# A change to a kernel

A Trainium2 kernel in raw Bass. Each change is traced through the code before it is run; then its result is given, and at the end why.

## The inputs

From the reference program:

~~~python
kernel_name = 'mk_prb_d1_jaxref_r8_4b669b'
~~~

The reference program's inputs, by name, type and shape:

~~~text
L0_attn_x: float32 [16, 512, 128]
L0_attn_W_qkv: float32 [128, 3072]
L0_attn_b_qkv: float32 [3072]
L0_attn_W_out: float32 [1024, 128]
L0_attn_b_out: float32 [128]
L0_ffn_wqkv: float32 [2, 128, 1536]
L0_ffn_q_scale: float32 [2, 64]
L0_ffn_k_scale: float32 [2, 64]
L0_ffn_wo: float32 [2, 512, 128]
L0_ffn_ln_g: float32 [2, 128]
L0_ffn_ln_b: float32 [2, 128]
L0_ffn_w1: float32 [2, 128, 682]
L0_ffn_b1: float32 [2, 682]
L0_ffn_w2: float32 [2, 341, 128]
L0_ffn_b2: float32 [2, 128]
~~~

## The kernel

This version passes the check below. Parts that the changes do not touch are left out, as marked.

~~~python
import numpy as np
from contextlib import ExitStack
import concourse.bass as bass
from concourse import mybir
F32 = mybir.dt.float32
F32R = mybir.dt.float32r
BF16 = mybir.dt.bfloat16
ALU = mybir.AluOpType
ACT = mybir.ActivationFunctionType
AX = mybir.AxisListType
BATCH, SEQ, DIM = 16, 512, 128
P = 128
TILES = SEQ // P
HEAD = 64
HEADS = 16
PAIRS = HEADS * HEAD // P
WINDOW = 64
DEPTH = 2
LHEADS = 8
LPAIRS = LHEADS * HEAD // P
INNER = LHEADS * HEAD
HID = int(DIM * 4 * 2 / 3)
HID_CHUNKS = [(c, min(P, HID - c)) for c in range(0, HID, P)]
BAND = P + WINDOW
QK_SCALE = 8.0
EPS = 1e-5
MASK_ROW = 16000.0
MASK_CAUSAL = -5.0
MASK_BAND = -float(2.0 ** 110)
CAUSAL_AT = [0, 512, 1024, 896]
CAUSAL_USES = [(0, 512, [(0, 0)]), (512, 512, [(1, 0), (3, 384)]), (1024, 256, [(2, 0)])]
MAX_USES = [[(0, 0), (1, P)], [(2, 0)], [(3, 0)]]
A_ROUND = [("a_proj", 1), ("a_st", 0), ("a_ot", -1), ("a_max", 1), ("a_out", -1), ("a_pv", 0, 0),
           ("a_neg", 1), ("a_pv", 0, 1)]
F_ROUND = [("f_st", 0), ("f_max", 1), ("f_ot", -1), ("f_pv", 0, 0), ("f_neg", 1), ("f_pv", 0, 1)]
F_FRONT = [("f_qk", 0), ("f_v", 0), ("f_qk", 1), ("f_qkt", 0), ("f_v", 1), ("f_qk", 2), ("f_v", 2),
           ("f_qkt", 1), ("f_qk", 3), ("f_v", 3), ("f_qkt", 2), ("f_qkt", 3)]
RING = 7
BANKS = {"f_first": 1, "a_proj": 2, "a_v": 1, "a_neg": 1, "a_ot": 1, "f_qk": 2, "f_v": 1, "f_qkt": 2, "f_neg": 1, "f_ot": 1,
         "f_wo": 1, "f_mean": 1, "f_var": 1, "f_rep": 1, "f_gate": 3, "f_up": 1, "f_down": 1, "out": 1, "xt": 1,
         "a_max": 6, "f_max": 4, "a_st": 6, "f_st": 4, "a_pv": 1, "f_pv": 1}
STEPS = {
# ... lines 43 to 71 left out
def rounds(steps, pairs, layer=()):
    return [(step[0], *layer, r + step[1], *step[2:]) for r in range(-1, pairs + 1) for step in steps
            if 0 <= r + step[1] < pairs]
def attention_tasks():
    out = []
    for task in rounds(A_ROUND, PAIRS):
        out.append(task)
        if task[0] == "a_proj" and task[1] % 2 == 0:
            out.append(("a_v", task[1] // 2, 0))
        elif task[0] == "a_max" and task[1] % 2 == 0:
            out.append(("a_v", task[1] // 2, 1))
    return out + [("a_end",)]
def heavy_tasks(l):
    start = [("f_first",)] if l == 0 else [("f_next",)]
    return start + [(kind, l, t) for kind, t in F_FRONT] + rounds(F_ROUND, LPAIRS, (l,)) + [("f_wo", l)]
def tail_tasks(l):
    out = [(kind, l) for kind in ("f_mean", "f_var", "f_rep", "f_gate")]
    return out + [("f_up", l, j) for j in range(len(HID_CHUNKS))] + [("f_down", l)]
def needs(task):
    kind, at = task[0], task[1:]
# ... lines 92 to 124 left out
    def ready(task):
        at = max([done[t][min(k, len(done[t]) - 1)] for t, k in needs(task)], default=0.0)
        for k in range(min(BANKS.get(task[0], 0), 4)):
            at = max(at, slots[(used + k) % RING])
        return at
# ... lines 130 to 133 left out
        task = streams[side][n[side]]
        n[side] += 1
        pe, steps, reads = STEPS[task[0]]
        at = start
# ... lines 138 to 152 left out
SCHEDULE = by_ready_time([[("norm",)] + heavy_tasks(0) + heavy_tasks(1),
                          tail_tasks(0) + tail_tasks(1) + [("out",)],
                          attention_tasks() + [("xt",)]])
def ahead(task):
    return task[0] in ("norm", "xt", "f_first") or (task[0][:2] == "f_" and len(task) > 1 and task[1] == 0)
def in_order(*tasks):
    at = [SCHEDULE.index(task) for task in tasks]
    return at == sorted(at)
# ... lines 161 to 163 left out
def earlier(task, which):
    at = SCHEDULE.index(task)
    for k in range(at - 1, at - 1 - len(SCHEDULE), -1):
        if which(SCHEDULE[k]):
            return SCHEDULE[k], k < 0
    raise ValueError(task)
class Signal:
    def __init__(self, sem, marks):
        self.sem = sem
        self.names = [(task, m) for task in SCHEDULE for m in marks.get(task[0], ())]
        self.at = {n: k + 1 for k, n in enumerate(self.names)}
        self.count = len(self.names)
    def sems(self, task):
        return [(self.sem, sum(n[0] == task for n in self.names))]
    def now(self, i, task, mark):
        return i * self.count + (self.count + self.at[task, mark])
    def before(self, i, task, mark):
        n = i * self.count + self.at[task, mark]
        return max(n, 0) if isinstance(i, int) else n
class Ring:
    def __init__(self, banks, filled, read, marks):
        self.banks, self.filled, self.read = banks, filled, read
        n = len(banks)
        self.use = {}
        self.per_slot = [0] * n
        k = 0
        for task in SCHEDULE:
            for m in marks.get(task[0], ()):
                self.per_slot[k % n] += 1
                self.use[task, m] = (k % n, self.per_slot[k % n])
                k += 1
    def sems(self, task, which):
        return [(which[slot], 1) for (t, _), (slot, _) in self.use.items() if t == task]
    def bank(self, task, mark):
        return self.banks[self.use[task, mark][0]]
    def wait_filled(self, engine, i, task, mark, before=False):
        slot, k = self.use[task, mark]
        per = self.per_slot[slot]
        n = k if before else per + k
        if isinstance(i, int) and i * per + n <= 0:
            return
        engine.wait_ge(self.filled[slot], i * per + n)
    def wait_read(self, engine, i, task, mark, before=False):
        slot, k = self.use[task, mark]
        per = self.per_slot[slot]
        n = k if before else per + k
        if isinstance(i, int) and i * per + n <= 0:
            return
        engine.wait_ge(self.read[slot], i * per + n)
    def wait_all_read(self, engine, i, uses):
        last = {self.use[u][0]: u for u in sorted(uses, key=lambda u: self.use[u][1])}
        for task, mark in last.values():
            self.wait_read(engine, i, task, mark)
    def claim(self, engine, i, task, mark, after=()):
        slot, k = self.use[task, mark]
        last = {slot: k - 1}
        for u in after:
            last[self.use[u][0]] = max(self.use[u][1], last.get(self.use[u][0], 0))
        for other, n in last.items():
            if isinstance(i, int) and (i + 1) * self.per_slot[other] + n == 0:
                continue
            engine.wait_ge(self.read[other], i * self.per_slot[other] + (self.per_slot[other] + n))
        return self.banks[slot]
    def raise_filled(self, ins, task, mark):
        ins.then_inc(self.filled[self.use[task, mark][0]], 1)
    def raise_read(self, ins, task, mark):
        ins.then_inc(self.read[self.use[task, mark][0]], 1)
def before_first(engine, ordered, sems_of, steps):
    counts, reached = {}, {}
    def raise_counts():
        for sem, n in counts.values():
            engine.sem_inc(sem, n)
        counts.clear()
    for task in SCHEDULE:
# ... lines 238 to 249 left out
def rope_tables():
# ... lines 251 to 259 left out
    cos, sin = np.cos(freqs), np.sin(freqs)
    sign = np.concatenate([-np.ones(HEAD // 2), np.ones(HEAD // 2)]).astype(np.float32)[None, :]
    out = np.stack([cos * scale * np.float32(QK_SCALE), sin * sign * scale * np.float32(QK_SCALE),
                    cos / scale, sin * sign / scale])
    return out.astype(np.float32)
def prenorm_attention_and_local_transformer(nc, x, W_qkv, b_qkv, W_out, b_out, wqkv, q_scale, k_scale,
                                            wo, ln_g, ln_b, w1, b1, w2, b2, rope, out):
    ctx = ExitStack()
    with ctx:
        def sb(name, shape, dt=F32):
            return ctx.enter_context(nc.sbuf_tensor(name, shape, dt))
        def sem(name):
            return ctx.enter_context(nc.semaphore(name))
# ... lines 273 to 275 left out
        Lwo = [sb(f"Lwo{l}", [P, LPAIRS, DIM]) for l in range(DEPTH)]
        Lw1 = [[sb(f"Lw1{l}_{s}", [P, 2 * HID], F32R) for s in ("hi", "lo")] for l in range(DEPTH)]
        Lw2 = [sb(f"Lw2{l}", [P, len(HID_CHUNKS), DIM]) for l in range(DEPTH)]
        bqkv = sb("bqkv", [P, 3 * PAIRS])
        bout = sb("bout", [P, 1])
        lng, lnb = sb("lng", [P, DEPTH]), sb("lnb", [P, DEPTH])
        b1s = sb("b1s", [P, DEPTH, 2, len(HID_CHUNKS)])
        b2s = sb("b2s", [P, DEPTH])
        rope_t = sb("rope_t", [P, DEPTH, 4, TILES, HEAD])
        ident = sb("ident", [P, P])
        identb = sb("identb", [P, P], BF16)
        mask_row = sb("mask_row", [P, P], BF16)
        future_q = sb("future_q", [P, P], BF16)
        future_k = sb("future_k", [P, P], BF16)
        band = sb("band", [P, 3, BAND], BF16)
        row_of = sb("row_of", [P, 2, P], BF16)
        later_q = sb("later_q", [P, 2, P], BF16)
        later_k = sb("later_k", [P, 2, P], BF16)
        outside = sb("outside", [P, 2, 3, BAND], BF16)
        ones = sb("ones", [P, P], BF16)
        minus_half = sb("minus_half", [P, LHEADS])
        center = sb("center", [P, P])
        mean_of = sb("mean_of", [P, 2])
        x_res = sb("x_res", [P, TILES, DIM])
        x_rows = sb("x_rows", [P, TILES, DIM])
        xT = [sb(f"xT_{s}", [P, SEQ], F32R) for s in ("hi", "lo")]
        h = sb("h", [P, TILES, DIM])
        hT = [sb(f"hT_{s}", [P, SEQ], F32R) for s in ("hi", "lo")]
        lT = [sb(f"lT_{s}", [P, SEQ], F32R) for s in ("hi", "lo")]
        resid = [sb(f"resid{k}", [P, SEQ + 1]) for k in range(3)]
        yT = sb("yT", [P, SEQ])
        stats = sb("stats", [P, TILES, 6])
# ... lines 308 to 316 left out
        Va = [sb(f"Va{b}", [P, TILES, 4, HEAD + 1]) for b in range(2)]
        neg = [sb(f"neg{b}", [P, TILES, P], BF16) for b in range(2)]
        negT = [sb(f"negT{b}", [P, SEQ], BF16) for b in range(2)]
        probs = [sb(f"probs{b}", [P, 1280]) for b in range(2)]
        Oa = sb("Oa", [P, TILES, P])
# ... lines 322 to 326 left out
        Qfm = sb("Qfm", [P, LPAIRS, SEQ], BF16)
        Kfm = sb("Kfm", [P, LPAIRS, SEQ], BF16)
        Vf = sb("Vf", [P, TILES, LHEADS, HEAD + 1])
        negf = [sb(f"negf{b}", [P, TILES, P], BF16) for b in range(2)]
        negfT = [sb(f"negfT{b}", [P, SEQ], BF16) for b in range(2)]
# ... lines 332 to 347 left out
        GLU = sb("GLU", [P, len(HID_CHUNKS), SEQ])
        banks = [ctx.enter_context(nc.psum_tensor(f"bank{k}", [P, 512], F32)) for k in range(8)]
        psum = Ring(banks[0:RING], [sem(f"bank{k}_filled") for k in range(RING)],
                    [sem(f"bank{k}_read") for k in range(RING)], dict(
            a_proj="qk", a_v="v", a_neg="m", a_ot="o", f_first="h", f_qk="qk", f_v="v", f_qkt="qk", f_neg="m", f_ot="o",
            f_wo="w", f_mean="c", f_var="v", f_rep="r", f_gate=(0, 1, 2), f_up="a", f_down="w", out="t", xt="x",
            a_max=[(u, j) for u in range(3) for j in range(2)], f_max=[(u, j) for u in range(2) for j in range(2)],
            a_st=[(u, j) for u in range(3) for j in range(2)], f_st=[(u, j) for u in range(2) for j in range(2)],
# ... lines 356 to 380 left out
        carried = {engine: sem(f"carried_{engine}") for engine in ("sp", "pool", "dve", "pe", "act")}
# ... lines 382 to 391 left out
        def stage(k):
            src, rows, n, _ = pieces[k]
            to = scratch[0:rows, k % 4, 0:n]
            return to.rearrange("p (c n) -> p c n", c=src.shape[1]) if len(src.shape) == 3 else to
        HALF = [slice(j * HEAD, (j + 1) * HEAD) for j in range(2)]
        LAST_UP = len(HID_CHUNKS) - 1
# ... lines 398 to 401 left out
        def _(sp):
            count = 0
            def param(dst, src):
                nonlocal count
                sp.dma_start(dst, src, allow_slow_non_contiguous=True).then_inc(params, 16)
                count += 16
            param(bqkv[:, :], b_qkv.rearrange("(c p) -> p c", p=P))
# ... lines 409 to 418 left out
                for s, src in enumerate((q_scale, k_scale)):
                    param(scales[:, l, 2 * s, :], src[l:l + 1, :].broadcast_to([P, HEAD]))
                    param(scales[:, l, 2 * s + 1, 0:hh], src[l:l + 1, hh:HEAD].broadcast_to([P, hh]))
                    param(scales[:, l, 2 * s + 1, hh:HEAD], src[l:l + 1, 0:hh].broadcast_to([P, hh]))
                for kind in range(4):
                    param(rope_t[:, l, kind, :, :], rope[kind].rearrange("(t p) d -> p t d", p=P))
            assert count == PARAMS, count
            sp.wait_ge(consts, CONSTS)
            for part in range(2):
                rows = slice(part * HEAD, (part + 1) * HEAD)
                for k in range(2):
                    of = slice(k * HEAD, (k + 1) * HEAD)
                    for dst, src in ((row_of, mask_row), (later_q, future_q), (later_k, future_k)):
                        sp.dma_start(dst[rows, k, :], src[of, :]).then_inc(halved, 16)
                    sp.dma_start(outside[rows, k, :, :], band[of, :, :]).then_inc(halved, 16)
            for k, (src, _, _, _) in enumerate(pieces):
                if k >= 4:
                    sp.wait_ge(split_lo, k - 3)
                sp.dma_start(stage(k), src).then_inc(staged[k % 4], 16)
            sp.dma_start(Wout[:, :, :], W_out.rearrange("(c p) n -> p c n", p=P)).then_inc(whole, 16)
            for l in range(DEPTH):
                sp.dma_start(Lwo[l][:, :, :], wo[l].rearrange("(c p) n -> p c n", p=P)).then_inc(whole, 16)
                for j, (c, n) in enumerate(HID_CHUNKS):
                    sp.dma_start(Lw2[l][0:n, j, :], w2[l, c:c + n, :]).then_inc(whole, 16)
            sp.sem_inc(stored, 16)
            def load(dst, row, done):
                sp.dma_start(dst, x[row].rearrange("a (t p) d -> p (a t) d", p=P)).then_inc(done, 16)
            load(x_res[:, :, :], slice(0, 1), x_loaded)
            sp.wait_ge(norm_ready.sem, norm_ready.now(-1, ("norm",), "n"))
            load(x_res[:, :, :], slice(1, 2), x_loaded)
            def sequence(i, last):
                sp.wait_ge(norm_ready.sem, norm_ready.now(i, ("norm",), "n"))
                sp.sem_inc(carried["sp"], 1)
                if last:
                    sp.sem_inc(x_loaded, 16)
                else:
                    load(x_res[:, :, :], bass.ds(i + 2, 1), x_loaded)
                psum.wait_read(sp, i, ("out",), "t", True)
                sp.sem_inc(carried["sp"], 1)
                load(x_rows[:, :, :], bass.ds(i, 1), x_again)
                psum.wait_read(sp, i, ("out",), "t")
                sp.sem_inc(carried["sp"], 1)
                sp.dma_start(out[bass.ds(i, 1)].rearrange("a (t p) d -> p (a t) d", p=P), out_a).then_inc(stored, 16)
            with sp.Fori(0, BATCH - 2) as i:
                sequence(i, False)
            for i in range(BATCH - 2, BATCH):
                sequence(i, True)
            sp.wait_ge(stored, 16 * BATCH + 16)
        @block.gpsimd
        def _(pool):
            g = nc.gpsimd
            made = [0]
            def const(ins):
                made[0] += 1
                ins.then_inc(consts, 1)
                pool.wait_ge(consts, made[0])
            def select(m, compare, fill, base, pattern, by_row):
                const(g.affine_select(out=m, in_=m, compare_op=compare, fill=fill, base=base, pattern=pattern,
                                      channel_multiplier=by_row))
            const(g.memset(ident[:, :], 0.0))
            select(ident[:, :], ALU.not_equal, 1.0, 0, [[-1, P]], 1)
            const(g.tensor_copy(identb[:, :], ident[:, :]))
            const(g.memset(mask_row[:, :], 0.0))
            select(mask_row[:, :], ALU.not_equal, MASK_ROW, 0, [[-1, P]], 1)
            const(g.memset(future_q[:, :], 0.0))
            select(future_q[:, :], ALU.is_ge, MASK_CAUSAL, 0, [[-1, P]], 1)
            const(g.memset(future_k[:, :], 0.0))
            select(future_k[:, :], ALU.is_ge, MASK_CAUSAL, 0, [[1, P]], -1)
            const(g.memset(band[:, :, :], 0.0))
            const(g.memset(band[:, 0, 0:WINDOW], MASK_BAND))
            select(band[:, :, :], ALU.is_ge, MASK_BAND, 0, [[0, 3], [1, BAND]], -1)
            select(band[:, :, :], ALU.is_ge, MASK_BAND, WINDOW, [[0, 3], [-1, BAND]], 1)
            const(g.memset(ones[:, :], 1.0))
            const(g.memset(minus_half[:, :], -0.5))
            for b in range(2):
                const(g.memset(Va[b][:, :, :, HEAD:HEAD + 1], 1.0))
            const(g.memset(Vf[:, :, :, HEAD:HEAD + 1], 1.0))
            for r in resid:
                const(g.memset(r[:, :], 0.0))
            const(g.memset(center[:, :], -1.0 / DIM))
            select(center[:, :], ALU.not_equal, 1.0 - 1.0 / DIM, 0, [[-1, P]], 1)
            const(g.memset(mean_of[:, :], 1.0 / DIM))
            for b in range(2):
                const(g.memset(neg[b][:, :, :], 0.0))
                const(g.memset(negf[b][:, :, :], 0.0))
                const(g.memset(lprobs[b][:, :, BAND:2 * P], 0.0))
            assert made[0] == CONSTS, made[0]
            def steps(i, tasks):
                for task in tasks:
                    kind = task[0]
                    if kind == "norm":
                        pool.wait_ge(norm_ready.sem, norm_ready.now(i, task, "e"))
                        g.tensor_tensor(rstd[:, :], var_eps[:, :], minus_half[:, 0:TILES], ALU.pow).then_inc(rstd_ready.sem, 1)
                    elif kind == "f_var":
                        psum.wait_read(pool, i, task, "v")
                        g.tensor_tensor(lrstd[:, :], lvar[:, :], minus_half[:, 0:TILES], ALU.pow).then_inc(rstd_ready.sem, 1)
                    elif kind == "f_qk":
                        for s, c in enumerate("qk"):
                            if s == 1:
                                pool.wait_ge(qk_ready.sem, qk_ready.now(i, task, "q"))
                            else:
                                t0, prev = earlier(task, lambda t: t[0] == "f_qk")
                                pool.wait_ge(qk_ready.sem, (qk_ready.before if prev else qk_ready.now)(i, t0, "k"))
                            pool.wait_ge(clip_ready.sem, clip_ready.now(i, task, c))
                            g.tensor_tensor(rnorm[s][:, :], ssc[s][:, :], minus_half[:, :], ALU.pow).then_inc(rnorm_ready.sem, 1)
                            if c == "k":
                                pool.wait_ge(turn_ready.sem, turn_ready.now(i, task, c))
                                g.tensor_tensor(turned, turn_a, turn_b, ALU.add).then_inc(turned_ready[c].sem, 1)
                            pool.wait_ge(rnorm_ready.sem, rnorm_ready.now(i, task, c))
                            pool.wait_ge(turned_ready[c].sem, turned_ready[c].now(i, task, c))
                            if task[2] > 0:
                                psum.wait_filled(pool, i, ("f_qkt", task[1], task[2] - 1), c)
                            g.tensor_tensor(heads(qkn[s]), heads(turned),
                                            rnorm[s][:, :].unsqueeze(2).broadcast_to([P, LHEADS, HEAD]),
                                            ALU.mult).then_inc(qk_ready.sem, 1)
# ... lines 534 to 537 left out
        def _(act):
# ... lines 539 to 543 left out
            act.wait_ge(split_lo, len(pieces))
            def high(i, task, mark, dst, src, func=ACT.Copy, **kw):
                psum.wait_filled(act, i, task, mark[0])
                a.activation(dst, src, func, **kw).then_inc(hi_ready.sem, 1)
            def alone(i, task, mark, dst, src, func=ACT.Copy, **kw):
                psum.wait_filled(act, i, task, mark)
                psum.raise_read(a.activation(dst, src, func, **kw), task, mark)
            def steps(i, tasks):
                for task in tasks:
# ... lines 553 to 606 left out
                    elif kind == "a_ot":
                        p = task[1]
                        t0, prev = earlier(task, lambda t: t[0] == "a_out")
                        act.wait_ge(out_ready.sem, (out_ready.before if prev else out_ready.now)(i, t0, "a"))
                        alone(i, task, "o", OaT[:, :], psum.bank(task, "o")[:, :], ACT.Identity,
                              bias=bqkv[:, 2 * PAIRS + p:2 * PAIRS + p + 1])
                    elif kind == "f_first":
                        psum.wait_read(act, i, ("f_down", 0), "w", True)
                        act.sem_inc(carried["act"], 1)
                        psum.wait_filled(act, i, task, "h")
# ... lines 617 to 624 left out
                    elif kind == "f_next":
                        t0, prev = earlier(task, lambda t: t[0] == "f_v" and t[2] == TILES - 1)
                        psum.wait_filled(act, i, t0, "v", prev)
                        act.sem_inc(carried["act"], 1)
                        psum.wait_read(act, i, ("f_down", 0), "w", True)
                        a.activation(hT[0][:, :], resid[1][:, 0:SEQ], ACT.Copy).then_inc(hi_ready.sem, 1)
                    elif kind == "f_qk":
# ... lines 632 to 686 left out
        def _(dve):
# ... lines 688 to 699 left out
            dve.wait_ge(consts, CONSTS)
            def low(i, task, mark, dst, src, hi):
                dve.wait_ge(hi_ready.sem, hi_ready.now(i, task, mark))
                psum.raise_read(v.tensor_tensor(dst, src, hi.bitcast(F32), ALU.subtract), task, mark)
            def token_norm(i, task, src):
# ... lines 705 to 708 left out
                dve.wait_ge(norm_ready.sem, norm_ready.now(i, task, "s"))
                dve.sem_inc(carried["dve"], 1)
                for t in range(TILES):
                    ins = v.bn_aggr(mv[:, t, :], stats[:, t, :])
                ins.then_inc(norm_ready.sem, 1)
                dve.wait_ge(norm_ready.sem, norm_ready.now(i, task, "a"))
                v.tensor_scalar(var_eps[:, :], mv[:, :, 1], EPS, None, ALU.add).then_inc(norm_ready.sem, 1)
                dve.wait_ge(rstd_ready.sem, rstd_ready.now(i, task, "p"))
                for t in range(TILES):
# ... lines 718 to 720 left out
            def steps(i, tasks):
                for task in tasks:
                    kind = task[0]
                    if kind == "norm":
                        dve.wait_ge(x_loaded, 16 * i + 32)
                        dve.sem_inc(carried["dve"], 1)
                        psum.wait_filled(dve, i, ("xt",), "x", True)
                        dve.sem_inc(carried["dve"], 1)
                        token_norm(i, task, x_res)
                    elif kind == "xt":
                        low(i, task, "x", xT[1][:, :], psum.bank(task, "x")[:, :], xT[0][:, :])
                    elif kind == "a_max":
                        p = task[1]
                        t0, prev = earlier(task, lambda t: t[0] == "a_neg" and t[1] % 2 == p % 2)
                        psum.wait_filled(dve, i, t0, "m", prev)
                        for u, parts in enumerate(MAX_USES):
                            for j in range(2):
                                psum.wait_filled(dve, i, task, (u, j))
                                for t, at in parts:
                                    ins = v.tensor_reduce(neg[p % 2][:, t, j * HEAD:j * HEAD + 1],
                                                          psum.bank(task, (u, j))[:, at:at + (t + 1) * P],
                                                          AX.X, ALU.max, negate=True)
                                psum.raise_read(ins, task, (u, j))
                    elif kind == "f_max":
                        p = task[2]
                        t0, prev = earlier(task, lambda t: t[0] == "f_neg" and t[2] % 2 == p % 2)
                        psum.wait_filled(dve, i, t0, "m", prev)
                        for u in range(2):
                            for j in range(2):
                                psum.wait_filled(dve, i, task, (u, j))
                                psum.raise_read(v.tensor_reduce(
                                    negf[p % 2][:, 2 * u:2 * u + 2, j * HEAD],
                                    psum.bank(task, (u, j))[:, 0:2 * BAND].rearrange("p (t n) -> p t n", t=2),
                                    AX.X, ALU.max, negate=True), task, (u, j))
                    elif kind in ("a_pv", "f_pv"):
                        j = task[-1]
                        rec, dst, ot = (rec_a, Oa, "a_ot") if kind == "a_pv" else (rec_f, Of, "f_ot")
                        bank = tiles_of(psum.bank(task, "v")[:, 0:TILES * (HEAD + 1)])
                        t0, prev = earlier(task, lambda t: t[0] == kind)
                        psum.wait_read(dve, i, t0, "v", prev)
                        psum.wait_filled(dve, i, task, "v")
                        v.reciprocal(rec[:, :], bank[:, :, HEAD]).then_inc(rec_ready.sem, 1)
                        if j == 0:
                            t0, prev = earlier(task, lambda t: t[0] == ot)
                            psum.wait_filled(dve, i, t0, "o", prev)
                        dve.wait_ge(rec_ready.sem, rec_ready.now(i, task, "r"))
                        psum.raise_read(v.tensor_tensor(dst[:, :, j * HEAD:(j + 1) * HEAD], bank[:, :, 0:HEAD],
                                                         rec[:, :].unsqueeze(2).broadcast_to([P, TILES, HEAD]), ALU.mult),
                                         task, "v")
                    elif kind in ("f_first", "f_next"):
                        src = resid[0 if kind == "f_first" else 1][:, 0:SEQ]
                        t0, prev = earlier(task, lambda t: t[0] == "f_v" and t[2] == TILES - 1)
                        psum.wait_filled(dve, i, t0, "v", prev)
                        dve.sem_inc(carried["dve"], 1)
                        dve.wait_ge(hi_ready.sem, hi_ready.now(i, task, "h"))
                        v.tensor_tensor(hT[1][:, :], src, hT[0][:, :].bitcast(F32), ALU.subtract).then_inc(lo_ready.sem, 1)
                    elif kind == "f_qk":
                        _, l, t = task
                        hh = HEAD // 2
                        for s, c in enumerate("qk"):
                            dve.wait_ge(squares_ready.sem, squares_ready.now(i, task, c))
                            src = heads(psum.bank(task, c))
                            def table(term, a, b):
                                return rope_t[:, l, 2 * s + term, t, a:b].unsqueeze(1).broadcast_to([P, LHEADS, b - a])
# ... lines 785 to 793 left out
                            psum.wait_read(dve, i, task, c)
                            v.tensor_scalar(ssc[s][:, :], ss[:, :], 1e-24, None, ALU.max).then_inc(clip_ready.sem, 1)
                            if c == "q":
                                t0, prev = earlier(task, lambda t: t[0] == "f_qk")
                                dve.wait_ge(qk_ready.sem, (qk_ready.before if prev else qk_ready.now)(i, t0, "k"))
                                dve.wait_ge(turn_ready.sem, turn_ready.now(i, task, c))
                                v.tensor_tensor(turned, turn_a, turn_b, ALU.add).then_inc(turned_ready[c].sem, 1)
                    elif kind == "f_wo":
                        l = task[1]
# ... lines 803 to 812 left out
                    elif kind == "f_rep":
# ... lines 814 to 820 left out
                        v.scalar_tensor_tensor(lT[1][:, :], scaled, lnb[:, l:l + 1], lT[0][:, :].bitcast(F32),
                                               ALU.add, ALU.subtract).then_inc(lo_ready.sem, 1)
                    elif kind == "f_up":
                        _, l, j = task
# ... lines 825 to 848 left out
                    elif kind == "a_end":
                        psum.wait_filled(dve, i, ("out",), "t", True)
                        dve.sem_inc(carried["dve"], 1)
                        dve.wait_ge(out_ready.sem, out_ready.now(i, ("a_out", PAIRS - 1), "a"))
                        v.tensor_scalar(aT, out_acc[:, :], bout[:, 0:1], None, ALU.add).then_inc(aT_ready.sem, 1)
                    elif kind == "out":
                        dve.wait_ge(x_again, 16 * i + 16)
# ... lines 856 to 863 left out
        def _(pe):
            mm = nc.tensor.matmul
            pe.wait_ge(consts, CONSTS)
            pe.wait_ge(halved, HALVED)
            pe.wait_ge(whole, WHOLE)
            pe.wait_ge(split_lo, len(pieces))
            def product(dst, left, right, first=True, last=True):
                mm(dst, left[0], right[0], start=first, stop=False)
                mm(dst, left[1], right[0], start=False, stop=False)
                return mm(dst, left[0], right[1], start=False, stop=last)
            def parts(pair, *index):
                return [t[index] for t in pair]
            def transposes(i, task, mark, src, after=()):
                bank = psum.claim(pe, i, task, mark, after)
                for t in range(TILES):
                    ins = nc.tensor.transpose(bank[:, t * P:(t + 1) * P], src(t), ident[:, :])
                psum.raise_filled(ins, task, mark)
            ALLP = slice(0, P)
            def tile(t):
                return slice(t * P, (t + 1) * P)
            def steps(i, tasks):
                for task in tasks:
# ... lines 886 to 889 left out
                    elif kind == "a_proj":
                        p = task[1]
                        if p == 0:
                            pe.wait_ge(hi_ready.sem, hi_ready.before(i, ("xt",), "x"))
                            psum.wait_read(pe, i, ("xt",), "x", True)
                            pe.sem_inc(carried["pe"], 1)
                        for c, m in enumerate("qk"):
                            bank = psum.claim(pe, i, task, m)
                            cols = slice(c * HEADS * HEAD + p * P, c * HEADS * HEAD + (p + 1) * P)
                            psum.raise_filled(product(bank[:, :], parts(Wqkv, ALLP, cols), parts(xT, ALLP)), task, m)
                    elif kind == "a_v":
# ... lines 901 to 903 left out
                        for k in range(2):
                            ins = product(bank[:, k * 2 * P:(k + 1) * 2 * P], parts(xT, ALLP, tile(2 * half + k)),
                                          parts(Wqkv, ALLP, cols))
                        psum.raise_filled(ins, task, "v")
                    elif kind == "a_max":
                        p = task[1]
                        pe.wait_ge(rough_ready.sem, rough_ready.now(i, ("a_proj", p), "k"))
                        Q, K = Qam[p % 2], Kam[p % 2]
                        for u, uses in enumerate(MAX_USES):
                            bank = [psum.claim(pe, i, task, (u, j)) for j in range(2)]
                            for t, at in uses:
                                n = (t + 1) * P
                                end = at + n
                                for j in range(2):
                                    mm(bank[j][:, at:end], Q[HALF[j], tile(t)], K[HALF[j], 0:n], start=True, stop=False)
                                for j in range(2):
                                    mm(bank[j][:, end - P:end], row_of[HALF[j], 0, :], later_q[HALF[j], 0, :],
                                       start=False, stop=False)
                                last = [mm(bank[j][:, end - HEAD:end], row_of[HALF[j], 1, :], later_q[HALF[j], 1, HEAD:P],
                                           start=False, stop=True) for j in range(2)]
                            for j in range(2):
                                psum.raise_filled(last[j], task, (u, j))
                    elif kind == "f_max":
                        _, l, p = task
                        if p == 0:
                            pe.wait_ge(rough_ready.sem, rough_ready.now(i, ("f_qkt", l, TILES - 1), "k"))
                        for u in range(2):
                            bank = [psum.claim(pe, i, task, (u, j)) for j in range(2)]
                            for k in range(2):
                                for j in range(2):
                                    mm(bank[j][:, 0:2 * BAND], row_of[HALF[j], k, :],
                                       outside[HALF[j], k, u:u + 2, :].rearrange("p a n -> p (a n)"),
                                       start=(k == 0), stop=False)
                            for k in range(2):
                                t = 2 * u + k
                                k0 = t * P - WINDOW if t else 0
                                at = k * BAND + (0 if t else WINDOW)
                                last = [mm(bank[j][:, at:(k + 1) * BAND], Qfm[HALF[j], p, tile(t)],
                                           Kfm[HALF[j], p, k0:(t + 1) * P], start=False, stop=(k == 1)) for j in range(2)]
                            for j in range(2):
                                psum.raise_filled(last[j], task, (u, j))
                    elif kind in ("a_neg", "f_neg"):
                        src, other, u = (neg, "a_max", 2) if kind == "a_neg" else (negf, "f_max", 1)
                        bank = psum.claim(pe, i, task, "m", [((other, *task[1:]), (k, 1)) for k in range(u + 1)])[:, :].bitcast(BF16)
                        for t in range(TILES):
                            ins = nc.tensor.transpose(bank[:, tile(t)], src[task[-1] % 2][:, t, :], identb[:, :])
                        psum.raise_filled(ins, task, "m")
                    elif kind == "a_st":
                        p = task[1]
                        after = [(("a_proj", p), "q"), (("a_proj", p), "k"), (("a_neg", p), "m")]
                        for u, (_, _, uses) in enumerate(CAUSAL_USES):
                            bank = [psum.claim(pe, i, task, (u, j), after if u == 0 else []) for j in range(2)]
                            for k, at in uses:
                                end = at + SEQ - k * P
                                queries = slice(k * P, SEQ)
                                for j in range(2):
                                    mm(bank[j][:, at:end], Ka[p % 2][HALF[j], tile(k)], Qa[p % 2][HALF[j], queries],
                                       start=True, stop=False)
                                for j in range(2):
                                    mm(bank[j][:, at:end], ones[HALF[j], :], negT[p % 2][HALF[j], queries],
                                       start=False, stop=False)
                                for j in range(2):
                                    mm(bank[j][:, at:at + HEAD], row_of[HALF[j], 0, :], later_k[HALF[j], 0, 0:HEAD],
                                       start=False, stop=False)
                                last = [mm(bank[j][:, at:at + P], row_of[HALF[j], 1, :], later_k[HALF[j], 1, :],
                                           start=False, stop=True) for j in range(2)]
                            for j in range(2):
                                psum.raise_filled(last[j], task, (u, j))
                    elif kind == "f_st":
                        _, l, p = task
                        after = [(("f_neg", l, p), "m")]
                        if p == 0:
                            after += [(("f_qkt", l, t), m) for t in range(TILES) for m in "qk"]
                        for u in range(2):
                            bank = [psum.claim(pe, i, task, (u, j), after if u == 0 else []) for j in range(2)]
                            for k in range(2):
                                for j in range(2):
                                    mm(bank[j][:, 0:2 * BAND], row_of[HALF[j], k, :],
                                       outside[HALF[j], k, 1:3, :].rearrange("p a n -> p (a n)"), start=(k == 0), stop=False)
                            for k in range(2):
                                t = 2 * u + k
                                n = min(BAND, SEQ - t * P)
                                at = k * BAND
                                queries = slice(t * P, t * P + n)
                                for j in range(2):
                                    mm(bank[j][:, at:at + n], Kf[HALF[j], p, tile(t)], Qf[HALF[j], p, queries],
                                       start=False, stop=False)
                                last = [mm(bank[j][:, at:at + n], ones[HALF[j], :], negfT[p % 2][HALF[j], queries],
                                           start=False, stop=(k == 1)) for j in range(2)]
                            for j in range(2):
                                psum.raise_filled(last[j], task, (u, j))
                    elif kind == "a_pv":
                        p, j = task[1], task[2]
                        bank = psum.claim(pe, i, task, "v", [(("a_v", p // 2, half), "v") for half in range(2)] +
                                          [(("a_st", p), (u, j)) for u in range(3)])
                        for t in range(TILES):
                            for k in range(t + 1):
                                at = CAUSAL_AT[k] + (t - k) * P
                                ins = mm(bank[:, t * (HEAD + 1):(t + 1) * (HEAD + 1)], probs[j][:, at:at + P],
                                         Va[p // 2 % 2][:, k, 2 * (p % 2) + j, :], start=(k == 0), stop=(k == t))
                        psum.raise_filled(ins, task, "v")
                    elif kind == "f_pv":
# ... lines 1006 to 1010 left out
                        for t in range(TILES):
                            to = bank[:, t * (HEAD + 1):(t + 1) * (HEAD + 1)]
                            ins = mm(to, lprobs[j][:, t, 0:P], Vf[:, t, 2 * p + j, :], start=True, stop=(t == 0))
                            if t > 0:
                                ins = mm(to, lprobs[j][:, t - 1, P:2 * P], Vf[:, t - 1, 2 * p + j, :], start=False, stop=True)
                        psum.raise_filled(ins, task, "v")
                    elif kind == "a_ot":
# ... lines 1018 to 1030 left out
                    elif kind == "f_qk":
                        _, l, t = task
                        if t == 0:
                            pe.wait_ge(lo_ready.sem, lo_ready.now(i, ("f_next",) if l else ("f_first",), "h"))
                        for c, m in enumerate("qk"):
                            bank = psum.claim(pe, i, task, m)
# ... lines 1037 to 1082 left out
                    elif kind == "f_down":
                        l = task[1]
                        bank = psum.claim(pe, i, task, "w", [(("f_up", l, LAST_UP), "a")])
                        for j, (c, m) in enumerate(HID_CHUNKS):
                            ins = mm(bank[:, :], Lw2[l][0:m, j, :], GLU[0:m, j, :], start=(j == 0), stop=(j == LAST_UP))
                        psum.raise_filled(ins, task, "w")
                    elif kind == "out":
                        pe.wait_ge(aT_ready.sem, aT_ready.now(i, ("a_end",), "a"))
                        bank = psum.claim(pe, i, task, "t", [(("f_down", DEPTH - 1), "w")])
                        for t in range(TILES):
                            mm(bank[:, tile(t)], aT[:, tile(t)], ident[:, :], start=True, stop=False)
                            ins = mm(bank[:, tile(t)], yT[:, tile(t)], ident[:, :], start=False, stop=True)
                        psum.raise_filled(ins, task, "t")
            before_first(pe, carried["pe"], lambda task: [e for sig in own["pe"] for e in sig.sems(task)] + psum.sems(task, psum.filled),
                         steps)
            with pe.Fori(0, BATCH) as i:
                steps(i, SCHEDULE)
PARAMS = 16 * (5 + DEPTH * (2 * len(HID_CHUNKS) + 6 + 4))
CONSTS = 30
HALVED = 16 * 16
WHOLE = 16 * (1 + DEPTH * (1 + len(HID_CHUNKS)))
_INS = ["L0_attn_x", "L0_attn_W_qkv", "L0_attn_b_qkv", "L0_attn_W_out", "L0_attn_b_out", "L0_ffn_wqkv",
        "L0_ffn_q_scale", "L0_ffn_k_scale", "L0_ffn_wo", "L0_ffn_ln_g", "L0_ffn_ln_b", "L0_ffn_w1", "L0_ffn_b1",
        "L0_ffn_w2", "L0_ffn_b2"]
def kernel(**inputs):
    import numpy as _np
    import concourse.bacc as _bacc
    from concourse import mybir as _mybir
    from concourse.bass_utils import run_bass_kernel_spmd as _run
    nc = _bacc.Bacc("TRN2", target_bir_lowering=False, num_devices=1, dynamic_dma_scratch_size=1024)
    arrays, args = {}, []
    for name in _INS:
        a = _np.ascontiguousarray(inputs[name])
        arrays[f"in_{name}"] = a
        args.append(nc.dram_tensor(f"in_{name}", a.shape, _mybir.dt.from_np(a.dtype), kind="ExternalInput").ap())
    rope = rope_tables()
    arrays["in_rope"] = rope
    args.append(nc.dram_tensor("in_rope", rope.shape, _mybir.dt.float32, kind="ExternalInput").ap())
    out = nc.dram_tensor("out_0", (BATCH, SEQ, DIM), _mybir.dt.float32, kind="ExternalOutput").ap()
# ... lines 1122 to 1125 left out
~~~

## The check

Each version is built for the chip and then run in the instruction-level simulator with its race detector on. The run must end, and the outputs must be finite and agree with the reference within bounds. A version can fail by a data race, a semaphore race, a deadlock, NaN or inf, wrong values, a read of memory that it has not written, or a refusal by the build. The simulator fills memory that was never written with NaN and refuses most reads of bytes that still belong to an earlier tile.

## Change 1, to the kernel above

~~~diff
--- before.py
+++ after.py
@@ -285,14 +285,13 @@
         ident = sb("ident", [P, P])
         identb = sb("identb", [P, P], BF16)
         mask_row = sb("mask_row", [P, P], BF16)
-        future_q = sb("future_q", [P, P], BF16)
         future_k = sb("future_k", [P, P], BF16)
         band = sb("band", [P, 3, BAND], BF16)
         row_of = sb("row_of", [P, 2, P], BF16)
-        later_q = sb("later_q", [P, 2, P], BF16)
+        future = sb("future", [P, SEQ], BF16)
         later_k = sb("later_k", [P, 2, P], BF16)
         outside = sb("outside", [P, 2, 3, BAND], BF16)
-        ones = sb("ones", [P, P], BF16)
+        minus_ones = sb("minus_ones", [P, P], BF16)
         minus_half = sb("minus_half", [P, LHEADS])
         center = sb("center", [P, P])
         mean_of = sb("mean_of", [P, 2])
@@ -428,7 +427,7 @@
                 rows = slice(part * HEAD, (part + 1) * HEAD)
                 for k in range(2):
                     of = slice(k * HEAD, (k + 1) * HEAD)
-                    for dst, src in ((row_of, mask_row), (later_q, future_q), (later_k, future_k)):
+                    for dst, src in ((row_of, mask_row), (later_k, future_k)):
                         sp.dma_start(dst[rows, k, :], src[of, :]).then_inc(halved, 16)
                     sp.dma_start(outside[rows, k, :, :], band[of, :, :]).then_inc(halved, 16)
             for k, (src, _, _, _) in enumerate(pieces):
@@ -480,15 +479,15 @@
             const(g.tensor_copy(identb[:, :], ident[:, :]))
             const(g.memset(mask_row[:, :], 0.0))
             select(mask_row[:, :], ALU.not_equal, MASK_ROW, 0, [[-1, P]], 1)
-            const(g.memset(future_q[:, :], 0.0))
-            select(future_q[:, :], ALU.is_ge, MASK_CAUSAL, 0, [[-1, P]], 1)
+            const(g.memset(future[:, :], 0.0))
+            select(future[:, SEQ - P:SEQ], ALU.is_ge, MASK_ROW * MASK_CAUSAL, 0, [[-1, P]], 1)
             const(g.memset(future_k[:, :], 0.0))
             select(future_k[:, :], ALU.is_ge, MASK_CAUSAL, 0, [[1, P]], -1)
             const(g.memset(band[:, :, :], 0.0))
             const(g.memset(band[:, 0, 0:WINDOW], MASK_BAND))
             select(band[:, :, :], ALU.is_ge, MASK_BAND, 0, [[0, 3], [1, BAND]], -1)
             select(band[:, :, :], ALU.is_ge, MASK_BAND, WINDOW, [[0, 3], [-1, BAND]], 1)
-            const(g.memset(ones[:, :], 1.0))
+            const(g.memset(minus_ones[:, :], -1.0))
             const(g.memset(minus_half[:, :], -0.5))
             for b in range(2):
                 const(g.memset(Va[b][:, :, :, HEAD:HEAD + 1], 1.0))
@@ -733,25 +732,33 @@
                         p = task[1]
                         t0, prev = earlier(task, lambda t: t[0] == "a_neg" and t[1] % 2 == p % 2)
                         psum.wait_filled(dve, i, t0, "m", prev)
+                        dve.sem_inc(carried["dve"], 1)
                         for u, parts in enumerate(MAX_USES):
                             for j in range(2):
                                 psum.wait_filled(dve, i, task, (u, j))
+                                dve.sem_inc(carried["dve"], 1)
                                 for t, at in parts:
-                                    ins = v.tensor_reduce(neg[p % 2][:, t, j * HEAD:j * HEAD + 1],
-                                                          psum.bank(task, (u, j))[:, at:at + (t + 1) * P],
-                                                          AX.X, ALU.max, negate=True)
+                                    n = (t + 1) * P
+                                    ins = v.tensor_tensor_reduce(
+                                        psum.bank(task, (u, j))[:, at:at + n], psum.bank(task, (u, j))[:, at:at + n], future[:, SEQ - n:SEQ],
+                                        1.0, -3.0e38, ALU.add, ALU.max, neg[p % 2][:, t, j * HEAD:j * HEAD + 1])
                                 psum.raise_read(ins, task, (u, j))
                     elif kind == "f_max":
                         p = task[2]
                         t0, prev = earlier(task, lambda t: t[0] == "f_neg" and t[2] % 2 == p % 2)
                         psum.wait_filled(dve, i, t0, "m", prev)
+                        dve.sem_inc(carried["dve"], 1)
                         for u in range(2):
                             for j in range(2):
                                 psum.wait_filled(dve, i, task, (u, j))
-                                psum.raise_read(v.tensor_reduce(
-                                    negf[p % 2][:, 2 * u:2 * u + 2, j * HEAD],
-                                    psum.bank(task, (u, j))[:, 0:2 * BAND].rearrange("p (t n) -> p t n", t=2),
-                                    AX.X, ALU.max, negate=True), task, (u, j))
+                                dve.sem_inc(carried["dve"], 1)
+                                for k in range(2):
+                                    t = 2 * u + k
+                                    ins = v.tensor_tensor_reduce(
+                                        psum.bank(task, (u, j))[:, k * BAND:(k + 1) * BAND], psum.bank(task, (u, j))[:, k * BAND:(k + 1) * BAND],
+                                        band[:, 1 if t else 0, :], 1.0, -3.0e38, ALU.add, ALU.max,
+                                        negf[p % 2][:, t, j * HEAD:j * HEAD + 1])
+                                psum.raise_read(ins, task, (u, j))
                     elif kind in ("a_pv", "f_pv"):
                         j = task[-1]
                         rec, dst, ot = (rec_a, Oa, "a_ot") if kind == "a_pv" else (rec_f, Of, "f_ot")
@@ -914,13 +921,8 @@
                             for t, at in uses:
                                 n = (t + 1) * P
                                 end = at + n
-                                for j in range(2):
-                                    mm(bank[j][:, at:end], Q[HALF[j], tile(t)], K[HALF[j], 0:n], start=True, stop=False)
-                                for j in range(2):
-                                    mm(bank[j][:, end - P:end], row_of[HALF[j], 0, :], later_q[HALF[j], 0, :],
-                                       start=False, stop=False)
-                                last = [mm(bank[j][:, end - HEAD:end], row_of[HALF[j], 1, :], later_q[HALF[j], 1, HEAD:P],
-                                           start=False, stop=True) for j in range(2)]
+                                last = [mm(bank[j][:, at:end], Q[HALF[j], tile(t)], K[HALF[j], 0:n], start=True, stop=True)
+                                        for j in range(2)]
                             for j in range(2):
                                 psum.raise_filled(last[j], task, (u, j))
                     elif kind == "f_max":
@@ -930,16 +932,15 @@
                         for u in range(2):
                             bank = [psum.claim(pe, i, task, (u, j)) for j in range(2)]
                             for k in range(2):
-                                for j in range(2):
-                                    mm(bank[j][:, 0:2 * BAND], row_of[HALF[j], k, :],
-                                       outside[HALF[j], k, u:u + 2, :].rearrange("p a n -> p (a n)"),
-                                       start=(k == 0), stop=False)
-                            for k in range(2):
                                 t = 2 * u + k
                                 k0 = t * P - WINDOW if t else 0
                                 at = k * BAND + (0 if t else WINDOW)
+                                if t == 0:
+                                    for j in range(2):
+                                        mm(bank[j][:, 0:WINDOW], Qfm[HALF[j], p, tile(t)], Kfm[HALF[j], p, 0:WINDOW],
+                                           start=True, stop=True)
                                 last = [mm(bank[j][:, at:(k + 1) * BAND], Qfm[HALF[j], p, tile(t)],
-                                           Kfm[HALF[j], p, k0:(t + 1) * P], start=False, stop=(k == 1)) for j in range(2)]
+                                           Kfm[HALF[j], p, k0:(t + 1) * P], start=True, stop=True) for j in range(2)]
                             for j in range(2):
                                 psum.raise_filled(last[j], task, (u, j))
                     elif kind in ("a_neg", "f_neg"):
@@ -960,7 +961,7 @@
                                     mm(bank[j][:, at:end], Ka[p % 2][HALF[j], tile(k)], Qa[p % 2][HALF[j], queries],
                                        start=True, stop=False)
                                 for j in range(2):
-                                    mm(bank[j][:, at:end], ones[HALF[j], :], negT[p % 2][HALF[j], queries],
+                                    mm(bank[j][:, at:end], minus_ones[HALF[j], :], negT[p % 2][HALF[j], queries],
                                        start=False, stop=False)
                                 for j in range(2):
                                     mm(bank[j][:, at:at + HEAD], row_of[HALF[j], 0, :], later_k[HALF[j], 0, 0:HEAD],
@@ -988,7 +989,7 @@
                                 for j in range(2):
                                     mm(bank[j][:, at:at + n], Kf[HALF[j], p, tile(t)], Qf[HALF[j], p, queries],
                                        start=False, stop=False)
-                                last = [mm(bank[j][:, at:at + n], ones[HALF[j], :], negfT[p % 2][HALF[j], queries],
+                                last = [mm(bank[j][:, at:at + n], minus_ones[HALF[j], :], negfT[p % 2][HALF[j], queries],
                                            start=False, stop=(k == 1)) for j in range(2)]
                             for j in range(2):
                                 psum.raise_filled(last[j], task, (u, j))
@@ -1099,7 +1100,7 @@
                 steps(i, SCHEDULE)
 PARAMS = 16 * (5 + DEPTH * (2 * len(HID_CHUNKS) + 6 + 4))
 CONSTS = 30
-HALVED = 16 * 16
+HALVED = 16 * 12
 WHOLE = 16 * (1 + DEPTH * (1 + len(HID_CHUNKS)))
 _INS = ["L0_attn_x", "L0_attn_W_qkv", "L0_attn_b_qkv", "L0_attn_W_out", "L0_attn_b_out", "L0_ffn_wqkv",
         "L0_ffn_q_scale", "L0_ffn_k_scale", "L0_ffn_wo", "L0_ffn_ln_g", "L0_ffn_ln_b", "L0_ffn_w1", "L0_ffn_b1",
~~~

### Trace

1. The hunks in order.
 - Tiles: `future_q` (256 B per partition), `later_q` (512 B) and `ones` go. `future` [P, 512] BF16 (1024 B) and `minus_ones` come.
 - SP: the `later_q` copies go from the `halved` DMA loop.
 - Pool constants: `future` is zeroed and its last 128 columns are selected to `MASK_ROW * MASK_CAUSAL`. `minus_ones` is memset to -1.0.
 - DVE `a_max` and `f_max`: `tensor_reduce(..., negate=True)` becomes `tensor_tensor_reduce`, which adds a mask, writes the PSUM bank in place and puts a max into `neg`/`negf`. `sem_inc(carried["dve"], 1)` follows each wait.
 - PE `a_max` and `f_max`: the mask matmuls go. `f_max` gains a matmul into columns 0:64 when t is 0.
 - PE `a_st` and `f_st`: `ones` becomes `minus_ones`.
 - `HALVED` goes from 256 to 192.

2. Counts. SP runs part 2 × k 2 × (2 + 1) = 12 DMAs, each +16, giving 192 = `HALVED`. Before it was 2 × 2 × 4 = 16 DMAs and 256. PE's `pe.wait_ge(halved, HALVED)` is therefore met exactly when all have landed. On Pool, a memset and a select replace a memset and a select, and one memset replaces one memset, so `made[0]` stays at 30 and the assert holds. Growth in SBUF is 1024 - 256 - 512 = 256 B per partition. The full total cannot be formed from the printed lines.

3. Who writes the new operands before DVE reads them? `future` and `band` are Pool constants, each raising `consts`. DVE begins its `steps` after `dve.wait_ge(consts, CONSTS)`, which closes this. SP also reads `band`, but only reads, after its own wait on `consts`. `minus_ones` is read by PE after `pe.wait_ge(consts, CONSTS)`.

4. Is the causal mask the same function? The select keeps 0 where p - c >= 0 and otherwise fills -80000, rounded in bf16 to -79872. The old product was 16000 × -5 = -80000 on the same elements: row block 0 masked c > p over 128 columns, row block 1 over the last 64. The DVE slice is `future[:, SEQ - n:SEQ]` with n = (t+1)·128.
 - t = 0: columns 384:512, just the diagonal block.
 - t = 1: 256:512, 128 zeros and then the diagonal block.
 - t = 3: 0:512.
 The diagonal lies on the last 128 keys each time. The output partition is the query, since `Q` is the stationary operand, so p is the query row as needed.

5. Is the band mask the same? For t = 0 slot 0 is used, whose columns 0:64 hold `MASK_BAND`; other tiles use slot 1. The old code used `outside[..., u:u + 2]`, slots 0,1 for u = 0 and 1,2 for u = 1. Slots 1 and 2 get identical zeros and selects, so using slot 1 for t = 2 and 3 changes nothing. Kept columns are p ≤ c ≤ p + 64, and c is key t·128 - 64 + c, so keys run from query - 64 to query. A score plus -2^110 is finite, and every row keeps at least its own key.

6. Are all bank columns read by DVE now written by PE, with the mask matmul over 0:384 gone? u = 0: t = 0 writes 0:64 with keys 0:64 and 64:192 with keys 0:128; t = 1 has k0 = 64 and writes 192:384 with 192 keys. u = 1: t = 2 writes 0:192 with keys 192:384, t = 3 writes 192:384 with keys 320:512. DVE reads k·192:(k+1)·192, fully covered. The filler at 0:64 is a finite score of real keys and is masked by slot 0. For `a_max`, u = 0 writes 0:128 and 128:384, u = 1 writes 0:384, u = 2 writes 0:512; the reads match.

7. Do several `start=True` matmuls in one bank destroy each other? The Trainium skill's PSUM page says `first_mm` clears bits over the bank, not data, and overwrites its own output. No matmul without start follows in these banks for this use, so no partial sum is lost. The two j halves come from different row tiles, which that page forbids in one bank at once; they go to `bank[0]` and `bank[1]`, separate consecutive ring slots.

8. Does DVE's new write into PSUM meet another access? The output is the very slice that was read, fp32, so the 4-byte write rule holds. Only one tensor input is in PSUM; `future` and `band` are in SBUF. PE releases the bank to DVE by `raise_filled(last[j], ...)`, on its last matmul for that half; matmuls complete in program order. PE returns through `claim`, which waits on `read` raised by `ins`, the last of the reductions for (u, j). Could the first of two reductions still be writing when the second completes? The skill's PSUM page gives a strict FIFO, and by its VectorE page the next operation starts only after the pipe drains, except for operations that are not held; these neighbours are one in-order stream with the same pipeline, writing disjoint columns, so the second cannot finish ahead of the first. The bank's next user begins with start or a transpose, so the DVE values left there never reach a sum.

9. Does `a_neg` read a complete `neg`? It claims after `(other, (k, 1))` for every u. Within DVE order j = 1 follows j = 0, so all eight columns are written. Reuse of `neg[p % 2]` waits on the earlier `a_neg` with the same parity being filled; that wait is still there, now carried by the first `sem_inc`. The wait on each (u, j) is carried by another `sem_inc` and stands ahead of the reduction in DVE's stream, so the reduction is not issued earlier.

10. Can the extra increments satisfy some wait early? In the printed lines `carried["dve"]` is incremented only by DVE, and the `ordered` argument of `before_first` is partly left out. Printed tasks already raise it varying numbers of times (`norm` twice, `a_end` once). The hidden lines settle it; no printed wait names it. Increments per sequence are 8 × 7 + 8 × 5 = 96 more, about 1600 over the run.

11. Sign. `negate=True` formerly stored -max; now accum with `ALU.max` from -3.0e38 stores +max. -3.0e38 lies inside fp32. Columns 0 and 64 of `neg` hold it, other columns are zero by memset. After the transpose, rows 0 and 64 of `negT` hold max; the contraction over a half's 64 rows with `minus_ones` gives -max, the old shift. `f_st` is changed likewise. bf16 rounding of max is symmetric in sign. The copies into `negT` and `negfT` are in left-out lines.

12. Legality of the instruction. The arguments read as out, in0, in1, scale, initial scalar, op0, op1, accumulator output. The accumulator output is [P, 1] bf16 in SBUF, and max loses nothing by accumulation beyond one final rounding. The VectorE page counts such an op as two instructions, main and accumulator read; only one SBUF tensor input exists, so the two-quadrant hang condition does not arise. The Trainium skill does not say whether the builder accepts a bf16 accumulator here.

13. Weighing. Masks, coverage, sign and counts all agree, and no certain fault was found. The riskiest new access is DVE's in-place PSUM write, closed by `psum.raise_read(ins, task, (u, j))` against `claim`. Residual risk lies in a refusal of the bf16 accumulator and in the unseen `before_first`. The forecast is a pass.

Verdict before the run: it passes the check (chance of passing: 77 in 100).

### Result

The version passed the check. It also gave the right result on a Trainium2 chip.

## Why change 1 passed

A near version failed with a data race:

~~~text
RaceCondition: Single-core race (core 0)
WRITE(masked) without proper synchronization with prior op WRITE(masked) which is DVE instruction #83, but this WRITE is only synchronized with DVE instructions through #82.
Prior Instruction I-1893 : DVE TENSOR_TENSOR_REDUCE_ADD_MAX wait:S[bank2_filled]>=10 out=[dt.bfloat16@masked_set:[[512, 128], [1, 192]], dt.bfloat16@negf0_set:[[512, 128], [1, 1]]] in=[dt.float32@bank2_set:[[512, 128], [1, 192]], dt.bfloat16@band_set:[[576, 128], [1, 192]], -300000000000000000000000000000000000000, 1] isa_opcode=174 verify=True op_name=TENSOR_TENSOR_REDUCE_ADD_MAX rd1_en=True subdim=0 shape=CustomDveShape.TTSS imm2=0.0 row=1 perf_max=0 stateful=False 
[cut]
~~~

From that version to this one:

~~~diff
--- before.py
+++ after.py
@@ -290,5 +290,4 @@
         row_of = sb("row_of", [P, 2, P], BF16)
         future = sb("future", [P, SEQ], BF16)
-        masked = sb("masked", [P, SEQ], BF16)
         later_k = sb("later_k", [P, 2, P], BF16)
         outside = sb("outside", [P, 2, 3, BAND], BF16)
@@ -734,11 +733,13 @@
                         t0, prev = earlier(task, lambda t: t[0] == "a_neg" and t[1] % 2 == p % 2)
                         psum.wait_filled(dve, i, t0, "m", prev)
+                        dve.sem_inc(carried["dve"], 1)
                         for u, parts in enumerate(MAX_USES):
                             for j in range(2):
                                 psum.wait_filled(dve, i, task, (u, j))
+                                dve.sem_inc(carried["dve"], 1)
                                 for t, at in parts:
                                     n = (t + 1) * P
                                     ins = v.tensor_tensor_reduce(
-                                        masked[:, 0:n], psum.bank(task, (u, j))[:, at:at + n], future[:, SEQ - n:SEQ],
+                                        psum.bank(task, (u, j))[:, at:at + n], psum.bank(task, (u, j))[:, at:at + n], future[:, SEQ - n:SEQ],
                                         1.0, -3.0e38, ALU.add, ALU.max, neg[p % 2][:, t, j * HEAD:j * HEAD + 1])
                                 psum.raise_read(ins, task, (u, j))
@@ -747,11 +748,13 @@
                         t0, prev = earlier(task, lambda t: t[0] == "f_neg" and t[2] % 2 == p % 2)
                         psum.wait_filled(dve, i, t0, "m", prev)
+                        dve.sem_inc(carried["dve"], 1)
                         for u in range(2):
                             for j in range(2):
                                 psum.wait_filled(dve, i, task, (u, j))
+                                dve.sem_inc(carried["dve"], 1)
                                 for k in range(2):
                                     t = 2 * u + k
                                     ins = v.tensor_tensor_reduce(
-                                        masked[:, 0:BAND], psum.bank(task, (u, j))[:, k * BAND:(k + 1) * BAND],
+                                        psum.bank(task, (u, j))[:, k * BAND:(k + 1) * BAND], psum.bank(task, (u, j))[:, k * BAND:(k + 1) * BAND],
                                         band[:, 1 if t else 0, :], 1.0, -3.0e38, ALU.add, ALU.max,
                                         negf[p % 2][:, t, j * HEAD:j * HEAD + 1])
~~~

The easiest break is the elementwise result of `tensor_tensor_reduce`, which nothing reads but which needs a destination. The near version sent all of them to one SBUF tile, `masked[:, 0:n]` and `masked[:, 0:BAND]`, so consecutive DVE reductions overwrote the same bytes. The message names a prior write of `masked` by DVE instruction #83 and a later write of `masked` synchronized only through #82. The later instruction is cut; it is likely the next reduction.

The deciding rule is in the message: an overlapping DVE write must be synchronized with the earlier one, and queue order did not count. The VectorE page likewise warns that the drain is not a data-visibility fence, though what it measures is read-after-write.

This version writes each result over the slice of the bank it reads. Within one bank use the slices are disjoint: 0:128 and 128:384 for `a_max` u = 0, 0:192 and 192:384 for each `f_max` use. When a bank comes round again the order is `psum.raise_read(ins, task, (u, j))`, PE's `claim`, PE's `raise_filled`, then DVE's `psum.wait_filled`. The added `dve.sem_inc(carried["dve"], 1)` lines differ too; which of them is needed was not run separately.

The trace in hindsight. The forecast was right. Step 8 decided it: disjoint columns within a bank, and `claim` between uses of it, are what the shared `masked` tile lacked.

Step 10 has one false count. It says `norm` raises `carried["dve"]` twice, but `token_norm`, which the `norm` branch calls, raises it a third time in the printed lines. Its "about 1600 over the run" is only rough: 16 sequences give 96 × 16 = 1536, and what `before_first` adds ahead of them is left out. The 96 itself is right: 8 × 7 + 8 × 5.

Step 12's doubt about a bf16 accumulator is settled: the near version's instruction was built with a bfloat16 `negf0` output, and this version passed. Steps 9 and 10 rest partly on left-out lines, in what the `carried` increments do; the pass shows they are harmless, not that each is needed.

To carry over. When a reduction is replaced by an instruction that also writes a full elementwise result, check who last wrote that discarded destination and what semaphore path separates the two writes, even on one engine. Writing it into the bank slice just read takes over the bank's existing read and filled handshake.
